# A change to a kernel

A Trainium2 kernel in raw Bass. Each change is traced through the code before it is run; then its result is given, and at the end why.

## The inputs

The reference program's inputs, by name, type and shape:

~~~text
r_dense: float32 [2048, 13]
r_sparse_idx: int32 [2048, 26]
L0_rec_emb_tables: float32 [26, 12500, 64]
L0_rec_dw1: float32 [13, 64]
L0_rec_db1: float32 [64]
L0_rec_dw2: float32 [64, 64]
L0_rec_db2: float32 [64]
L0_rec_ow1: float32 [2079, 512]
L0_rec_ob1: float32 [512]
L0_rec_ow2: float32 [512, 256]
L0_rec_ob2: float32 [256]
L0_rec_ow3: float32 [256, 128]
L0_rec_ob3: float32 [128]
L0_rec_ow4: float32 [128, 1]
L0_rec_ob4: float32 [1]
~~~

## The kernel

This version passes the check below.

~~~python
from contextlib import ExitStack
import numpy as np
import concourse.bass as bass
from concourse import mybir
F32 = mybir.dt.float32
I32 = mybir.dt.int32
U32 = mybir.dt.uint32
ALU = mybir.AluOpType
ACT = mybir.ActivationFunctionType
P = 128
GROUPS = [(0, 4), (4, 8), (8, 12), (12, 13)]
HALVES = [(0, 8), (8, 13)]
BATCHES = [(0, 4), (4, 8), (8, 12), (12, 15), (15, 16)]
def kernel_body(
    nc: bass.Bass,
    dense_t: bass.AP,
    idx: bass.AP,
    first: bass.AP,
    table: bass.AP,
    dw1: bass.AP,
    dw2: bass.AP,
    ow1: bass.AP,
    ow1_pairs: bass.AP,
    ow2: bass.AP,
    ow3: bass.AP,
    ow4: bass.AP,
    biases: bass.AP,
    ident: bass.AP,
    out: bass.AP,
    V: int,
):
    ND, B = dense_t.shape
    D = dw1.shape[1]
    H1, H2, H3 = ow1.shape[1], ow2.shape[1], ow3.shape[1]
    TILES = B // P
    NF = idx.shape[2]
    NP = NF // 2
    SLOTS = NF + 1
    NDELTA = (SLOTS - 1) // 2
    NPAIR = SLOTS * NDELTA
    QUAD = 32
    PC = 3
    PR = ow1_pairs.shape[0] // PC
    M1, M2 = H1 // P, H2 // P
    CHUNK = 512
    RING = 4
    NG = len(GROUPS)
    N = max(b - a for a, b in BATCHES) * P
    SETS = P // QUAD
    HALF = QUAD // 2
    GCOLS = SETS * SLOTS
    assert PR * PC >= NPAIR + 1 and PR <= P and 2 * D == P and H3 == P and H1 == CHUNK and GROUPS[-1][1] == NP
    assert TILES == BATCHES[-1][1] == 16
    with ExitStack() as ctx:
        def sb(name, shape, dt=F32):
            return ctx.enter_context(nc.sbuf_tensor(name, shape, dt))
        def psum(name, shape):
            return ctx.enter_context(nc.psum_tensor(name, shape, F32))
        def sem(name):
            return ctx.enter_context(nc.semaphore(name))
        tr_ps = psum("tr_ps", [P, 2, CHUNK])
        gram_ps = psum("gram_ps", [P, SETS, CHUNK])
        l1_ps = [psum(f"l1_ps{i}", [P, CHUNK]) for i in range(2)]
        first_sb = sb("first_sb", [P, 2, NF], I32)
        idx_raw = sb("idx_raw", [P, TILES, NF], I32)
        wrap = sb("wrap", [P, TILES, NF])
        idx_f = sb("idx_f", [P, TILES, NF])
        rows = sb("rows", [P, TILES, NF], U32)
        emb = sb("emb", [P, RING, NP, 2 * D])
        feat = [sb(f"feat{i}", [P, NP, P]) for i in range(2)]
        slots = [sb(f"slots{i}", [D, QUAD, SETS, QUAD]) for i in range(2)]
        gram_c = sb("gram_c", [P, QUAD, SLOTS])
        gram_b = [sb(f"gram_b{i}", [P, SLOTS + NDELTA, QUAD]) for i in range(2)]
        pairs_b = [sb(f"pairs_b{i}", [P, PC * PR]) for i in range(2)]
        pairs = [sb(f"pairs{i}", [PR, PC, P]) for i in range(2)]
        dense_sb = sb("dense_sb", [ND, B])
        dense_h = sb("dense_h", [D, B])
        dense_e = sb("dense_e", [D, B])
        dw1_sb = sb("dw1_sb", [ND, D])
        dw2_sb = sb("dw2_sb", [D, D])
        w1_sb = sb("w1_sb", [P, NP, H1])
        w1d_sb = sb("w1d_sb", [D, H1])
        w1p_sb = sb("w1p_sb", [PR, PC, H1])
        w2_sb = sb("w2_sb", [P, M1, H2])
        w3_sb = sb("w3_sb", [P, M2, H3])
        w4_sb = sb("w4_sb", [P, 1])
        bias_sb = sb("bias_sb", [P, 6])
        ident_sb = sb("ident_sb", [P, P])
        h1 = [sb(f"h1_{i}", [P, H1]) for i in range(2)]
        h1t = [sb(f"h1t{i}", [P, M1, N]) for i in range(2)]
        h2 = sb("h2", [P, M2, N])
        h3 = sb("h3", [P, N])
        y = sb("y", [1, B])
        OB2, OB3, DB1, DB2, OB4 = 0, M2, M2 + 1, M2 + 2, M2 + 3
        first_in = sem("first_in")
        idx_in = sem("idx_in")
        dense_w_in = sem("dense_w_in")
        ident_in = sem("ident_in")
        w1_in = [sem(f"w1_in{n}") for n in range(NG)]
        w1x_in = sem("w1x_in")
        w234_in = sem("w234_in")
        gathered = [[sem(f"gathered{r}_{n}") for n in range(NG)] for r in range(RING)]
        out_stored = sem("out_stored")
        idx_step = sem("idx_step")
        rows_in = sem("rows_in")
        consts_in = sem("consts_in")
        dense1_done = sem("dense1_done")
        dense2_done = sem("dense2_done")
        dense_h_ready = sem("dense_h_ready")
        dense_e_ready = sem("dense_e_ready")
        transposed = sem("transposed")
        feat_act = sem("feat_act")
        feat_dve = sem("feat_dve")
        dense_slot = sem("dense_slot")
        slots_act = sem("slots_act")
        slots_dve = sem("slots_dve")
        gram_done = sem("gram_done")
        gram_act = sem("gram_act")
        gram_dve = sem("gram_dve")
        gram_turned = sem("gram_turned")
        gram_ext = sem("gram_ext")
        pairs_picked = sem("pairs_picked")
        pairs_turned = sem("pairs_turned")
        pairs_in = sem("pairs_in")
        l1_done = sem("l1_done")
        h1_ready = sem("h1_ready")
        h1_turned = sem("h1_turned")
        h1t_ready = sem("h1t_ready")
        l2_done = sem("l2_done")
        l3_done = sem("l3_done")
        l4_done = sem("l4_done")
        upper_out = sem("upper_out")
        w1_dram = ow1[D:D + NP * P, :].rearrange("(k p) n -> p k n", p=P)
        block = ctx.enter_context(nc.Block())
        LOOP = TILES - 1
        def stage(t):
            b, s = divmod(t - 6, 4)
            return (b, s) if b >= 0 else (None, None)
        def upper_cols(b):
            return (BATCHES[b][1] - BATCHES[b][0]) * P
        def features_of(t):
            if t == 12:
                return [(11, 0, 14), (12, 0, 5)]
            if t == 13:
                return [(12, 5, 14), (13, 0, 10)]
            return [(t - 1, 0, 14)] if t >= 1 else []
        @block.sync
        def _(sp):
            sp.dma_start(first_sb[:], first).then_inc(first_in, 16)
            sp.dma_start(ident_sb[:], ident).then_inc(ident_in, 16)
            for n, (a, b) in enumerate(GROUPS):
                sp.dma_start(w1_sb[:, a:b, :], w1_dram[:, a:b, :]).then_inc(w1_in[n], 16)
            sp.dma_start(w1d_sb[:], ow1[0:D, :]).then_inc(w1x_in, 16)
            sp.dma_start(w1p_sb[:], ow1_pairs.rearrange("(c r) n -> r c n", r=PR)).then_inc(w1x_in, 16)
            sp.dma_start(w2_sb[:], ow2.rearrange("(k p) n -> p k n", p=P)).then_inc(w234_in, 16)
            sp.dma_start(w3_sb[:], ow3.rearrange("(k p) n -> p k n", p=P)).then_inc(w234_in, 16)
            sp.dma_start(w4_sb[:], ow4).then_inc(w234_in, 16)
            for b, (a, e) in enumerate(BATCHES):
                sp.wait_ge(upper_out, 4 * b + 4)
                sp.dma_start(out[a * P:e * P, :].rearrange("b o -> o b"), y[:, a * P:e * P]).then_inc(out_stored, 16)
            sp.wait_ge(out_stored, 16 * len(BATCHES))
        @block.gpsimd
        def _(pool):
            for t in range(TILES):
                pool.wait_ge(rows_in, min(t, 1) + 1)
                if t >= 3:
                    pool.wait_ge(transposed, (t - 3) * NG + 2)
                for n, (a, b) in enumerate(GROUPS):
                    for c in range(2 * a, 2 * b):
                        pool.indirect_dma_start(
                            out=emb[:, t % RING, c // 2, c % 2 * D:(c % 2 + 1) * D], out_offset=None, in_=table,
                            in_offset=bass.IndirectOffsetOnAxis(ap=rows[:, t, c:c + 1], axis=0),
                        ).then_inc(gathered[t % RING][n], 16)
        @block.vector
        def _(dve):
            step = 0
            for a, b in ((0, 1), (1, TILES)):
                if a == 0:
                    dve.wait_ge(first_in, 16)
                    r = first_sb[:, 1:2, :]
                else:
                    dve.wait_ge(idx_in, 16)
                    r = idx_raw[:, a:b, :]
                w, f = wrap[:, a:b, :], idx_f[:, a:b, :]
                base = first_sb[:, 0:1, :].to_broadcast([P, b - a, NF])
                nc.vector.tensor_scalar(w, r, 0.0, float(V), ALU.is_lt, ALU.mult).then_inc(idx_step, 1)
                dve.wait_ge(idx_step, step + 1)
                nc.vector.scalar_tensor_tensor(out=f, in0=r, scalar=float(-V), in1=w,
                                               op0=ALU.max, op1=ALU.add).then_inc(idx_step, 1)
                dve.wait_ge(idx_step, step + 2)
                nc.vector.scalar_tensor_tensor(out=rows[:, a:b, :], in0=f, scalar=float(V - 1), in1=base,
                                               op0=ALU.min, op1=ALU.add).then_inc(rows_in, 1)
                step += 2
            for i in range(2):
                nc.vector.memset(slots[i][:, :, :, SLOTS:QUAD], 0.0).then_inc(consts_in, 1)
                nc.vector.memset(pairs_b[i][:, NPAIR:NPAIR + 1], 1.0).then_inc(consts_in, 1)
                nc.vector.memset(pairs_b[i][:, NPAIR + 1:PC * PR], 0.0).then_inc(consts_in, 1)
            dve.wait_ge(dense_w_in, 4 * 16)
            def evac_features(t, n):
                a, b = GROUPS[n]
                src = tr_ps[:, n % 2, 0:(b - a) * P].rearrange("p (k c) -> p k c", c=P)
                dve.wait_ge(transposed, t * NG + n + 1)
                nc.vector.tensor_copy(feat[t % 2][:, a:b, :], src).then_inc(feat_dve, 1)
            def odd_slots(t, h):
                a, b = HALVES[h]
                src = feat[t % 2][D:P, a:b, :].rearrange("p k (c i) -> p i c k", i=QUAD)
                dve.wait_ge(feat_act, 2 * t + h + 1)
                dve.wait_ge(feat_dve, 2 * t + h + 1)
                nc.vector.tensor_copy(slots[t % 2][:, :, :, NP + a:NP + b], src).then_inc(slots_dve, 1)
            def pairs_copy(t):
                dve.wait_ge(pairs_turned, t + 1)
                nc.vector.tensor_copy(pairs[t % 2][:], tr_ps[0:PR, 0, 0:PC * P].rearrange(
                    "p (c b) -> p c b", b=P)).then_inc(pairs_in, 1)
            def hidden1_turn(t):
                dve.wait_ge(h1_turned, t + 1)
                b = sum(t >= e for _, e in BATCHES)
                c = (t - BATCHES[b][0]) * P
                nc.vector.tensor_copy(h1t[b % 2][:, :, c:c + P],
                                      l1_ps[t % 2][:].rearrange("p (m b) -> p m b", b=P)).then_inc(h1t_ready, 1)
            def gram_copies(t, half):
                dve.wait_ge(gram_done, 2 * t + half + 1)
                for q in (2, 3):
                    src = gram_ps[q * QUAD:(q + 1) * QUAD, :, q * SLOTS:q * SLOTS + (SETS - 1) * GCOLS + SLOTS]
                    src = bass.AP(tensor=src.tensor, offset=src.offset,
                                  ap=[src.ap[0], [CHUNK, SETS], [GCOLS, SETS], [1, SLOTS]])
                    last = nc.vector.tensor_copy(
                        gram_c[q * QUAD:(q + 1) * QUAD, half * HALF:(half + 1) * HALF, :].rearrange(
                            "p (k r) g -> p k r g", r=SETS), src)
                last.then_inc(gram_dve, 1)
            def turn_gram(t):
                dve.wait_ge(gram_act, 2 * t + 2)
                dve.wait_ge(gram_dve, 2 * t + 2)
                if t >= 2:
                    dve.wait_ge(pairs_picked, t - 1)
                nc.vector.transpose(gram_b[t % 2][:, 0:SLOTS, :],
                                    gram_c[:].rearrange("p i g -> p g i")).then_inc(gram_turned, 1)
            def hidden2(b):
                n = upper_cols(b)
                dve.wait_ge(l2_done, 2 * b + 2)
                nc.vector.tensor_scalar(h2[:, 1, 0:n], tr_ps[:, 1, 0:n], bias_sb[:, OB2 + 1:OB2 + 2], 0.0,
                                        ALU.add, ALU.max).then_inc(upper_out, 1)
            for t in range(LOOP):
                if stage(t - 1)[1] == 1:
                    hidden2(stage(t - 1)[0])
                if t >= 2:
                    gram_copies(t - 2, 1)
                evac_features(t, 1)
                if t >= 2:
                    turn_gram(t - 2)
                if 3 <= t <= 12:
                    hidden1_turn(t - 3)
                evac_features(t, 3)
                if t >= 2:
                    pairs_copy(t - 2)
                if t >= 1:
                    gram_copies(t - 1, 0)
                odd_slots(t, 0)
                odd_slots(t, 1)
                if t in (12, 13):
                    hidden1_turn(t - 2)
            gram_copies(13, 1)
            turn_gram(13)
            hidden1_turn(12)
            gram_copies(14, 0)
            gram_copies(14, 1)
            turn_gram(14)
            evac_features(15, 1)
            pairs_copy(13)
            pairs_copy(14)
            hidden1_turn(13)
            evac_features(15, 3)
            odd_slots(15, 0)
            odd_slots(15, 1)
            hidden1_turn(14)
            hidden2(2)
            gram_copies(15, 0)
            gram_copies(15, 1)
            turn_gram(15)
            hidden2(3)
            pairs_copy(15)
            hidden1_turn(15)
            hidden2(4)
        @block.scalar
        def _(act):
            act.dma_start(idx_raw[:], idx).then_inc(idx_in, 16)
            act.dma_start(bias_sb[:], biases).then_inc(dense_w_in, 16)
            act.dma_start(dense_sb[:], dense_t).then_inc(dense_w_in, 16)
            act.dma_start(dw1_sb[:], dw1).then_inc(dense_w_in, 16)
            act.dma_start(dw2_sb[:], dw2).then_inc(dense_w_in, 16)
            act.wait_ge(dense_w_in, 4 * 16)
            for c in range(B // CHUNK):
                cols = slice(c * CHUNK, (c + 1) * CHUNK)
                act.wait_ge(dense1_done, c + 1)
                nc.scalar.activation(dense_h[:, cols], gram_ps[0:D, c, :], ACT.Relu,
                                     bias=bias_sb[0:D, DB1:DB1 + 1]).then_inc(dense_h_ready, 1)
            for c in range(B // CHUNK):
                cols = slice(c * CHUNK, (c + 1) * CHUNK)
                act.wait_ge(dense2_done, c + 1)
                nc.scalar.activation(dense_e[:, cols], gram_ps[0:D, c, :], ACT.Relu,
                                     bias=bias_sb[0:D, DB2:DB2 + 1]).then_inc(dense_e_ready, 1)
            act.wait_ge(dense_e_ready, B // CHUNK)
            def evac_features(t, n):
                a, b = GROUPS[n]
                src = tr_ps[:, n % 2, 0:(b - a) * P].rearrange("p (k c) -> p k c", c=P)
                act.wait_ge(transposed, t * NG + n + 1)
                nc.scalar.copy(feat[t % 2][:, a:b, :], src).then_inc(feat_act, 1)
            def even_slots(t, h):
                a, b = HALVES[h]
                src = feat[t % 2][0:D, a:b, :].rearrange("p k (c i) -> p i c k", i=QUAD)
                act.wait_ge(feat_act, 2 * t + h + 1)
                act.wait_ge(feat_dve, 2 * t + h + 1)
                nc.scalar.copy(slots[t % 2][:, :, :, a:b], src).then_inc(slots_act, 1)
            def gram_copies(t, half):
                act.wait_ge(gram_done, 2 * t + half + 1)
                for q in (0, 1):
                    src = gram_ps[q * QUAD:(q + 1) * QUAD, :, q * SLOTS:q * SLOTS + (SETS - 1) * GCOLS + SLOTS]
                    src = bass.AP(tensor=src.tensor, offset=src.offset,
                                  ap=[src.ap[0], [CHUNK, SETS], [GCOLS, SETS], [1, SLOTS]])
                    last = nc.scalar.copy(
                        gram_c[q * QUAD:(q + 1) * QUAD, half * HALF:(half + 1) * HALF, :].rearrange(
                            "p (k r) g -> p k r g", r=SETS), src)
                last.then_inc(gram_act, 1)
            def pick_pairs(t):
                act.wait_ge(gram_turned, t + 1)
                g = gram_b[t % 2]
                nc.scalar.copy(g[:, SLOTS:SLOTS + NDELTA, SLOTS - NDELTA:SLOTS],
                               g[:, 0:NDELTA, SLOTS - NDELTA:SLOTS]).then_inc(gram_ext, 1)
                act.wait_ge(gram_ext, t + 1)
                flat = g[:].rearrange("p g f -> p (g f)")
                src = bass.AP(tensor=flat.tensor, offset=flat.offset + QUAD,
                              ap=[flat.ap[0], [QUAD + 1, SLOTS], [QUAD, NDELTA]])
                nc.scalar.copy(pairs_b[t % 2][:, 0:NPAIR].rearrange("p (s d) -> p s d", d=NDELTA), src).then_inc(
                    pairs_picked, 1)
            def hidden1(t):
                act.wait_ge(l1_done, t + 1)
                nc.scalar.activation(h1[t % 2][:], l1_ps[t % 2][:], ACT.Relu).then_inc(h1_ready, 1)
            def hidden2(b):
                n = upper_cols(b)
                act.wait_ge(l2_done, 2 * b + 1)
                nc.scalar.activation(h2[:, 0, 0:n], tr_ps[:, 1, 0:n], ACT.Relu,
                                     bias=bias_sb[:, OB2:OB2 + 1]).then_inc(upper_out, 1)
            def hidden3(b):
                n = upper_cols(b)
                act.wait_ge(l3_done, b + 1)
                nc.scalar.activation(h3[:, 0:n], tr_ps[:, 1, 0:n], ACT.Relu,
                                     bias=bias_sb[:, OB3:OB3 + 1]).then_inc(upper_out, 1)
            def result(b):
                n, c = upper_cols(b), BATCHES[b][0] * P
                act.wait_ge(l4_done, b + 1)
                nc.scalar.activation(y[0:1, c:c + n], tr_ps[0:1, 1, 0:n], ACT.Identity,
                                     bias=bias_sb[0:1, OB4:OB4 + 1]).then_inc(upper_out, 1)
            def dense_slots(t):
                nc.scalar.copy(slots[t % 2][:, :, :, NF], dense_e[:, t * P:(t + 1) * P].rearrange(
                    "p (c i) -> p i c", i=QUAD)).then_inc(dense_slot, 1)
            for t in range(LOOP):
                b, s = stage(t - 1)
                if s == 0:
                    hidden2(b)
                elif s == 2:
                    hidden3(b)
                elif s == 3:
                    result(b)
                if t >= 2:
                    gram_copies(t - 2, 1)
                evac_features(t, 0)
                evac_features(t, 2)
                if t >= 2:
                    pick_pairs(t - 2)
                if t >= 1:
                    gram_copies(t - 1, 0)
                dense_slots(t)
                even_slots(t, 0)
                even_slots(t, 1)
                if t >= 2:
                    hidden1(t - 2)
            gram_copies(13, 1)
            pick_pairs(13)
            gram_copies(14, 0)
            gram_copies(14, 1)
            pick_pairs(14)
            hidden2(2)
            evac_features(15, 0)
            hidden1(13)
            hidden1(14)
            evac_features(15, 2)
            dense_slots(15)
            even_slots(15, 0)
            even_slots(15, 1)
            gram_copies(15, 0)
            hidden3(2)
            result(2)
            gram_copies(15, 1)
            hidden2(3)
            pick_pairs(15)
            hidden1(15)
            hidden3(3)
            result(3)
            hidden2(4)
            hidden3(4)
            result(4)
        @block.tensor
        def _(pe):
            pe.wait_ge(dense_w_in, 4 * 16)
            for c in range(B // CHUNK):
                nc.tensor.matmul(gram_ps[0:D, c, :], dw1_sb[:], dense_sb[:, c * CHUNK:(c + 1) * CHUNK],
                                 start=True, stop=True).then_inc(dense1_done, 1)
            for c in range(B // CHUNK):
                pe.wait_ge(dense_h_ready, c + 1)
                nc.tensor.matmul(gram_ps[0:D, c, :], dw2_sb[:], dense_h[:, c * CHUNK:(c + 1) * CHUNK],
                                 start=True, stop=True).then_inc(dense2_done, 1)
            pe.wait_ge(ident_in, 16)
            pe.wait_ge(consts_in, 6)
            pe.wait_ge(dense_e_ready, B // CHUNK)
            def transposes(t, n):
                a, b = GROUPS[n]
                if 2 * t + n // 2 > 0:
                    pe.wait_ge((feat_act, feat_dve)[n % 2], 2 * t + n // 2)
                if n == 0 and t >= 3:
                    pe.wait_ge(pairs_in, min(t - 2, 13))
                if n == 1 and stage(t - 1)[0] is not None:
                    pe.wait_ge(upper_out, 4 * stage(t - 1)[0] + stage(t - 1)[1] + 1)
                pe.wait_ge(gathered[t % RING][n], (t // RING + 1) * 32 * (b - a))
                for k in range(a, b):
                    last = nc.tensor.transpose(tr_ps[:, n % 2, (k - a) * P:(k - a + 1) * P], emb[:, t % RING, k, :],
                                               ident_sb[:])
                last.then_inc(transposed, 1)
            def turn_pairs(t, evacuated):
                pe.wait_ge(feat_act, evacuated)
                if t >= 1:
                    pe.wait_ge(pairs_in, t)
                pe.wait_ge(pairs_picked, t + 1)
                for c in range(PC):
                    mm = nc.tensor.transpose(tr_ps[0:PR, 0, c * P:(c + 1) * P],
                                             pairs_b[t % 2][:, c * PR:(c + 1) * PR], ident_sb[:])
                mm.then_inc(pairs_turned, 1)
            def gram(t, half):
                if half == 0:
                    pe.wait_ge(dense_slot, t + 1)
                    pe.wait_ge(slots_act, 2 * t + 2)
                    pe.wait_ge(slots_dve, 2 * t + 2)
                if 2 * t + half > 0:
                    pe.wait_ge(gram_act, 2 * t + half)
                    pe.wait_ge(gram_dve, 2 * t + half)
                for i in range(half * HALF, (half + 1) * HALF):
                    k, r = i % HALF // SETS, i % SETS
                    mm = nc.tensor.matmul(gram_ps[:, k, r * GCOLS:(r + 1) * GCOLS], slots[t % 2][:, i].rearrange("p c f -> p (c f)"),
                                          slots[t % 2][:, i, :, 0:SLOTS],
                                          start=True, stop=True)
                mm.then_inc(gram_done, 1)
            def features1(t, a, b):
                for n in range(a, b):
                    if n == 0:
                        if t == 0:
                            pe.wait_ge(w1x_in, 32)
                            for w in w1_in:
                                pe.wait_ge(w, 16)
                        if t >= 2:
                            pe.wait_ge(h1t_ready, t - 1)
                        nc.tensor.matmul(l1_ps[t % 2][:], dense_e[:, t * P:(t + 1) * P], w1d_sb[:],
                                         start=True, stop=False)
                    else:
                        if n in (1, 9):
                            pe.wait_ge(feat_act, 2 * t + 1 + n // 9)
                            pe.wait_ge(feat_dve, 2 * t + 1 + n // 9)
                        nc.tensor.matmul(l1_ps[t % 2][:], feat[t % 2][:, n - 1, :], w1_sb[:, n - 1, :],
                                         start=False, stop=False)
            def pairs1(t):
                pe.wait_ge(pairs_in, t + 1)
                for c in range(PC):
                    mm = nc.tensor.matmul(l1_ps[t % 2][:], pairs[t % 2][:, c, :], w1p_sb[:, c, :],
                                          start=False, stop=c == PC - 1)
                mm.then_inc(l1_done, 1)
            def turn_hidden1(t):
                pe.wait_ge(h1_ready, t + 1)
                for m in range(M1):
                    mm = nc.tensor.transpose(l1_ps[t % 2][:, m * P:(m + 1) * P], h1[t % 2][:, m * P:(m + 1) * P],
                                             ident_sb[:])
                mm.then_inc(h1_turned, 1)
            def upper(b, s, newest):
                n = upper_cols(b)
                pe.wait_ge(feat_dve, 2 * newest + 2)
                if b + s > 0:
                    pe.wait_ge(upper_out, 4 * b + s)
                if s == 0:
                    pe.wait_ge(h1t_ready, BATCHES[b][1])
                    if b == 0:
                        pe.wait_ge(w234_in, 48)
                if s in (0, 1):
                    for k in range(M1):
                        mm = nc.tensor.matmul(tr_ps[:, 1, 0:n], w2_sb[:, k, s * P:(s + 1) * P], h1t[b % 2][:, k, 0:n],
                                              start=(k == 0), stop=(k == M1 - 1))
                    mm.then_inc(l2_done, 1)
                elif s == 2:
                    for k in range(M2):
                        mm = nc.tensor.matmul(tr_ps[:, 1, 0:n], w3_sb[:, k, :], h2[:, k, 0:n],
                                              start=(k == 0), stop=(k == M2 - 1))
                    mm.then_inc(l3_done, 1)
                else:
                    nc.tensor.matmul(tr_ps[0:1, 1, 0:n], w4_sb[:], h3[:, 0:n], start=True, stop=True).then_inc(l4_done, 1)
            for t in range(LOOP - 1):
                transposes(t, 0)
                transposes(t, 1)
                if 3 <= t <= 12:
                    turn_hidden1(t - 3)
                transposes(t, 2)
                transposes(t, 3)
                if t >= 1:
                    gram(t - 1, 0)
                if t >= 2:
                    turn_pairs(t - 2, 2 * t + 2)
                    pairs1(t - 2)
                for n, (u, a, b) in enumerate(features_of(t)):
                    if n == 0:
                        features1(u, a, a + 5)
                        gram(t - 1, 1)
                        features1(u, a + 5, b)
                    else:
                        turn_hidden1(t - 2)
                        features1(u, a, b)
                if stage(t)[0] is not None:
                    upper(*stage(t), t)
            transposes(14, 0)
            transposes(14, 1)
            transposes(14, 2)
            transposes(14, 3)
            gram(13, 0)
            turn_pairs(12, 30)
            pairs1(12)
            features1(13, 10, 14)
            gram(13, 1)
            turn_hidden1(12)
            features1(14, 0, 7)
            gram(14, 0)
            features1(14, 7, 14)
            gram(14, 1)
            upper(2, 0, 14)
            transposes(15, 0)
            transposes(15, 1)
            turn_pairs(13, 31)
            pairs1(13)
            turn_pairs(14, 31)
            pairs1(14)
            turn_hidden1(13)
            features1(15, 0, 9)
            pe.wait_ge(pairs_in, 15)
            transposes(15, 2)
            transposes(15, 3)
            features1(15, 9, 14)
            turn_hidden1(14)
            upper(2, 1, 15)
            gram(15, 0)
            upper(2, 2, 15)
            upper(2, 3, 15)
            gram(15, 1)
            upper(3, 0, 15)
            upper(3, 1, 15)
            turn_pairs(15, 32)
            pairs1(15)
            upper(3, 2, 15)
            turn_hidden1(15)
            upper(3, 3, 15)
            for s in range(4):
                upper(4, s, 15)
def pair_rows(slots, deltas, emb_of_slot):
    n = len(emb_of_slot)
    number = {}
    for f in range(n):
        for g in range(f + 1, n):
            number[f, g] = len(number)
    order = []
    for s in range(slots):
        for d in range(1, deltas + 1):
            f, g = emb_of_slot[s], emb_of_slot[(s + d) % slots]
            order.append(number[min(f, g), max(f, g)])
    return order
def kernel(**inputs):
    import numpy as _np
    import concourse.bacc as _bacc
    from concourse import mybir as _mybir
    from concourse.bass_utils import run_bass_kernel_spmd as _run
    x = {k.removeprefix("L0_rec_"): _np.asarray(v) for k, v in inputs.items()}
    NF, V, D = x["emb_tables"].shape
    B = x["r_dense"].shape[0]
    NP, SLOTS = NF // 2, NF + 1
    tiles = B // P
    idx = x["r_sparse_idx"].reshape(tiles, P, NF).transpose(1, 0, 2)
    emb_of_slot = [2 * k + 1 for k in range(NP)] + [2 * k + 2 for k in range(NP)] + [0]
    ow1_pairs = _np.zeros((3 * 118, x["ow1"].shape[1]), _np.float32)
    ow1_pairs[0:351] = x["ow1"][SLOTS * D:][_np.array(pair_rows(SLOTS, NF // 2, emb_of_slot))]
    ow1_pairs[351] = x["ob1"]
    biases = _np.zeros((P, 6), _np.float32)
    biases[:, 0:2] = x["ob2"].reshape(2, P).T
    biases[:, 2] = x["ob3"]
    biases[0:D, 3] = x["db1"]
    biases[0:D, 4] = x["db2"]
    biases[0, 5] = x["ob4"][0]
    base = _np.tile(_np.arange(NF, dtype=_np.int32) * V, (P, 1))
    arrays = {
        "dense_t_dram": x["r_dense"].T,
        "idx_dram": idx,
        "first_dram": _np.stack([base, idx[:, 0]], axis=1),
        "table_dram": x["emb_tables"].reshape(NF * V, D),
        "dw1_dram": x["dw1"],
        "dw2_dram": x["dw2"],
        "ow1_dram": x["ow1"],
        "ow1_pairs_dram": ow1_pairs,
        "ow2_dram": x["ow2"],
        "ow3_dram": x["ow3"],
        "ow4_dram": x["ow4"],
        "biases_dram": biases,
        "ident_dram": _np.eye(P, dtype=_np.float32),
    }
    arrays = {k: _np.ascontiguousarray(v) for k, v in arrays.items()}
    nc = _bacc.Bacc("TRN2", target_bir_lowering=False, num_devices=1)
    args = [nc.dram_tensor(k, a.shape, _mybir.dt.from_np(a.dtype), kind="ExternalInput").ap()
            for k, a in arrays.items()]
    args.append(nc.dram_tensor("out_dram", (B, 1), F32, kind="ExternalOutput").ap())
    kernel_body(nc, *args, V)
    r = _run(nc, [arrays], core_ids=[0])
    return r.results[0]["out_dram"]
~~~

## The check

Each version is built for the chip and then run in the instruction-level simulator with its race detector on. The run must end, and the outputs must be finite and agree with the reference within bounds. A version can fail by a data race, a semaphore race, a deadlock, NaN or inf, wrong values, a read of memory that it has not written, or a refusal by the build. The simulator fills memory that was never written with NaN and refuses most reads of bytes that still belong to an earlier tile. The race detector takes semaphore waits and drains, with what follows from them, as order. Queue order serves between TensorE's matmuls and transposes, except in the row-tile case below; on another engine it does not order a compute instruction's write after an earlier compute instruction's read, whatever the distance. It also counts as data races, when nothing orders them, two engines on one PSUM bank and 32-partition quadrant, reads included; two matmuls from different row tiles of one tiling mode into one bank and quadrant; and two Pool instructions in which different Q7 cores both read or both write the same 16 partitions, the cores being counted from each operand's start partition. A wait on an engine's compute instruction covers its earlier compute instructions. Most reads of SBUF or PSUM bytes last written under another tensor's name are refused, padding included.

## Change 1, to the kernel above

~~~diff
--- before.py
+++ after.py
@@ -9,7 +9,6 @@
 ACT = mybir.ActivationFunctionType
 P = 128
 GROUPS = [(0, 4), (4, 8), (8, 12), (12, 13)]
-HALVES = [(0, 8), (8, 13)]
 BATCHES = [(0, 4), (4, 8), (8, 12), (12, 15), (15, 16)]
 def kernel_body(
     nc: bass.Bass,
@@ -68,7 +67,7 @@
         rows = sb("rows", [P, TILES, NF], U32)
         emb = sb("emb", [P, RING, NP, 2 * D])
         feat = [sb(f"feat{i}", [P, NP, P]) for i in range(2)]
-        slots = [sb(f"slots{i}", [D, QUAD, SETS, QUAD]) for i in range(2)]
+        slots = [sb(f"slots{i}", [P, HALF, SETS, QUAD]) for i in range(2)]
         gram_c = sb("gram_c", [P, QUAD, SLOTS])
         gram_b = [sb(f"gram_b{i}", [P, SLOTS + NDELTA, QUAD]) for i in range(2)]
         pairs_b = [sb(f"pairs_b{i}", [P, PC * PR]) for i in range(2)]
@@ -138,12 +137,10 @@
             return (b, s) if b >= 0 else (None, None)
         def upper_cols(b):
             return (BATCHES[b][1] - BATCHES[b][0]) * P
+        LEAD = {8: 3, 9: 6, 10: 9, 11: 12, 12: 14}
         def features_of(t):
-            if t == 12:
-                return [(11, 0, 14), (12, 0, 5)]
-            if t == 13:
-                return [(12, 5, 14), (13, 0, 10)]
-            return [(t - 1, 0, 14)] if t >= 1 else []
+            behind = (t - 1, LEAD.get(t - 1, 0), 14)
+            return [behind, (t, 0, LEAD[t])] if t in LEAD else [behind]
         @block.sync
         def _(sp):
             sp.dma_start(first_sb[:], first).then_inc(first_in, 16)
@@ -201,12 +198,13 @@
                 src = tr_ps[:, n % 2, 0:(b - a) * P].rearrange("p (k c) -> p k c", c=P)
                 dve.wait_ge(transposed, t * NG + n + 1)
                 nc.vector.tensor_copy(feat[t % 2][:, a:b, :], src).then_inc(feat_dve, 1)
-            def odd_slots(t, h):
-                a, b = HALVES[h]
-                src = feat[t % 2][D:P, a:b, :].rearrange("p k (c i) -> p i c k", i=QUAD)
-                dve.wait_ge(feat_act, 2 * t + h + 1)
-                dve.wait_ge(feat_dve, 2 * t + h + 1)
-                nc.vector.tensor_copy(slots[t % 2][:, :, :, NP + a:NP + b], src).then_inc(slots_dve, 1)
+            def odd_slots(t):
+                dve.wait_ge(feat_act, 2 * t + 2)
+                dve.wait_ge(feat_dve, 2 * t + 2)
+                for h in range(2):
+                    src = feat[t % 2][D:P].rearrange("p k (c h j) -> p h j c k", h=2, j=HALF)[:, h]
+                    last = nc.vector.tensor_copy(slots[t % 2][h * D:(h + 1) * D, :, :, NP:2 * NP], src)
+                last.then_inc(slots_dve, 1)
             def pairs_copy(t):
                 dve.wait_ge(pairs_turned, t + 1)
                 nc.vector.tensor_copy(pairs[t % 2][:], tr_ps[0:PR, 0, 0:PC * P].rearrange(
@@ -220,12 +218,11 @@
             def gram_copies(t, half):
                 dve.wait_ge(gram_done, 2 * t + half + 1)
                 for q in (2, 3):
-                    src = gram_ps[q * QUAD:(q + 1) * QUAD, :, q * SLOTS:q * SLOTS + (SETS - 1) * GCOLS + SLOTS]
-                    src = bass.AP(tensor=src.tensor, offset=src.offset,
-                                  ap=[src.ap[0], [CHUNK, SETS], [GCOLS, SETS], [1, SLOTS]])
-                    last = nc.vector.tensor_copy(
-                        gram_c[q * QUAD:(q + 1) * QUAD, half * HALF:(half + 1) * HALF, :].rearrange(
-                            "p (k r) g -> p k r g", r=SETS), src)
+                    rows_q = slice(q * QUAD, (q + 1) * QUAD)
+                    src = gram_ps[rows_q, :, 0:SETS * GCOLS].rearrange(
+                        "p (h k) (r c g) -> p h k r c g", h=2, r=SETS, c=SETS)[:, :, :, :, q, :]
+                    dst = gram_c[rows_q].rearrange("p (h w k r) g -> p h w k r g", h=2, w=2, k=2)[:, :, half]
+                    last = nc.vector.tensor_copy(dst, src)
                 last.then_inc(gram_dve, 1)
             def turn_gram(t):
                 dve.wait_ge(gram_act, 2 * t + 2)
@@ -239,7 +236,7 @@
                 dve.wait_ge(l2_done, 2 * b + 2)
                 nc.vector.tensor_scalar(h2[:, 1, 0:n], tr_ps[:, 1, 0:n], bias_sb[:, OB2 + 1:OB2 + 2], 0.0,
                                         ALU.add, ALU.max).then_inc(upper_out, 1)
-            for t in range(LOOP):
+            for t in range(LOOP - 1):
                 if stage(t - 1)[1] == 1:
                     hidden2(stage(t - 1)[0])
                 if t >= 2:
@@ -247,36 +244,41 @@
                 evac_features(t, 1)
                 if t >= 2:
                     turn_gram(t - 2)
-                if 3 <= t <= 12:
+                if 3 <= t <= 8:
                     hidden1_turn(t - 3)
                 evac_features(t, 3)
                 if t >= 2:
                     pairs_copy(t - 2)
                 if t >= 1:
                     gram_copies(t - 1, 0)
-                odd_slots(t, 0)
-                odd_slots(t, 1)
-                if t in (12, 13):
+                odd_slots(t)
+                if t >= 8:
                     hidden1_turn(t - 2)
+            gram_copies(12, 1)
+            turn_gram(12)
+            gram_copies(13, 0)
             gram_copies(13, 1)
+            evac_features(14, 1)
             turn_gram(13)
+            evac_features(14, 3)
+            pairs_copy(12)
+            odd_slots(14)
             hidden1_turn(12)
+            pairs_copy(13)
             gram_copies(14, 0)
+            hidden2(2)
             gram_copies(14, 1)
             turn_gram(14)
             evac_features(15, 1)
-            pairs_copy(13)
             pairs_copy(14)
             hidden1_turn(13)
             evac_features(15, 3)
-            odd_slots(15, 0)
-            odd_slots(15, 1)
+            odd_slots(15)
             hidden1_turn(14)
-            hidden2(2)
             gram_copies(15, 0)
+            hidden2(3)
             gram_copies(15, 1)
             turn_gram(15)
-            hidden2(3)
             pairs_copy(15)
             hidden1_turn(15)
             hidden2(4)
@@ -304,21 +306,21 @@
                 src = tr_ps[:, n % 2, 0:(b - a) * P].rearrange("p (k c) -> p k c", c=P)
                 act.wait_ge(transposed, t * NG + n + 1)
                 nc.scalar.copy(feat[t % 2][:, a:b, :], src).then_inc(feat_act, 1)
-            def even_slots(t, h):
-                a, b = HALVES[h]
-                src = feat[t % 2][0:D, a:b, :].rearrange("p k (c i) -> p i c k", i=QUAD)
-                act.wait_ge(feat_act, 2 * t + h + 1)
-                act.wait_ge(feat_dve, 2 * t + h + 1)
-                nc.scalar.copy(slots[t % 2][:, :, :, a:b], src).then_inc(slots_act, 1)
+            def even_slots(t):
+                act.wait_ge(feat_act, 2 * t + 2)
+                act.wait_ge(feat_dve, 2 * t + 2)
+                for h in range(2):
+                    src = feat[t % 2][0:D].rearrange("p k (c h j) -> p h j c k", h=2, j=HALF)[:, h]
+                    last = nc.scalar.copy(slots[t % 2][h * D:(h + 1) * D, :, :, 0:NP], src)
+                last.then_inc(slots_act, 1)
             def gram_copies(t, half):
                 act.wait_ge(gram_done, 2 * t + half + 1)
                 for q in (0, 1):
-                    src = gram_ps[q * QUAD:(q + 1) * QUAD, :, q * SLOTS:q * SLOTS + (SETS - 1) * GCOLS + SLOTS]
-                    src = bass.AP(tensor=src.tensor, offset=src.offset,
-                                  ap=[src.ap[0], [CHUNK, SETS], [GCOLS, SETS], [1, SLOTS]])
-                    last = nc.scalar.copy(
-                        gram_c[q * QUAD:(q + 1) * QUAD, half * HALF:(half + 1) * HALF, :].rearrange(
-                            "p (k r) g -> p k r g", r=SETS), src)
+                    rows_q = slice(q * QUAD, (q + 1) * QUAD)
+                    src = gram_ps[rows_q, :, 0:SETS * GCOLS].rearrange(
+                        "p (h k) (r c g) -> p h k r c g", h=2, r=SETS, c=SETS)[:, :, :, :, q, :]
+                    dst = gram_c[rows_q].rearrange("p (h w k r) g -> p h w k r g", h=2, w=2, k=2)[:, :, half]
+                    last = nc.scalar.copy(dst, src)
                 last.then_inc(gram_act, 1)
             def pick_pairs(t):
                 act.wait_ge(gram_turned, t + 1)
@@ -350,9 +352,11 @@
                 nc.scalar.activation(y[0:1, c:c + n], tr_ps[0:1, 1, 0:n], ACT.Identity,
                                      bias=bias_sb[0:1, OB4:OB4 + 1]).then_inc(upper_out, 1)
             def dense_slots(t):
-                nc.scalar.copy(slots[t % 2][:, :, :, NF], dense_e[:, t * P:(t + 1) * P].rearrange(
-                    "p (c i) -> p i c", i=QUAD)).then_inc(dense_slot, 1)
-            for t in range(LOOP):
+                src = dense_e[:, t * P:(t + 1) * P].rearrange("p (c h j) -> p h j c", h=2, j=HALF)
+                for h in range(2):
+                    last = nc.scalar.copy(slots[t % 2][h * D:(h + 1) * D, :, :, NF], src[:, h])
+                last.then_inc(dense_slot, 1)
+            for t in range(LOOP - 1):
                 b, s = stage(t - 1)
                 if s == 0:
                     hidden2(b)
@@ -369,32 +373,39 @@
                 if t >= 1:
                     gram_copies(t - 1, 0)
                 dense_slots(t)
-                even_slots(t, 0)
-                even_slots(t, 1)
+                even_slots(t)
                 if t >= 2:
                     hidden1(t - 2)
+            gram_copies(12, 1)
+            pick_pairs(12)
+            gram_copies(13, 0)
             gram_copies(13, 1)
+            result(1)
+            evac_features(14, 0)
+            evac_features(14, 2)
+            dense_slots(14)
+            even_slots(14)
+            hidden1(12)
             pick_pairs(13)
+            hidden1(13)
             gram_copies(14, 0)
+            hidden2(2)
             gram_copies(14, 1)
             pick_pairs(14)
-            hidden2(2)
             evac_features(15, 0)
-            hidden1(13)
             hidden1(14)
+            hidden3(2)
+            result(2)
             evac_features(15, 2)
             dense_slots(15)
-            even_slots(15, 0)
-            even_slots(15, 1)
+            even_slots(15)
+            hidden2(3)
             gram_copies(15, 0)
-            hidden3(2)
-            result(2)
             gram_copies(15, 1)
-            hidden2(3)
             pick_pairs(15)
-            hidden1(15)
             hidden3(3)
             result(3)
+            hidden1(15)
             hidden2(4)
             hidden3(4)
             result(4)
@@ -436,16 +447,18 @@
             def gram(t, half):
                 if half == 0:
                     pe.wait_ge(dense_slot, t + 1)
-                    pe.wait_ge(slots_act, 2 * t + 2)
-                    pe.wait_ge(slots_dve, 2 * t + 2)
+                    pe.wait_ge(slots_act, t + 1)
+                    pe.wait_ge(slots_dve, t + 1)
                 if 2 * t + half > 0:
                     pe.wait_ge(gram_act, 2 * t + half)
                     pe.wait_ge(gram_dve, 2 * t + half)
-                for i in range(half * HALF, (half + 1) * HALF):
-                    k, r = i % HALF // SETS, i % SETS
-                    mm = nc.tensor.matmul(gram_ps[:, k, r * GCOLS:(r + 1) * GCOLS], slots[t % 2][:, i].rearrange("p c f -> p (c f)"),
-                                          slots[t % 2][:, i, :, 0:SLOTS],
-                                          start=True, stop=True)
+                for j in range(half * HALF // 2, (half + 1) * HALF // 2):
+                    for h in range(2):
+                        x = slots[t % 2][h * D:(h + 1) * D, j]
+                        bank, r = 2 * h + j // SETS % 2, j % SETS
+                        mm = nc.tensor.matmul(gram_ps[:, bank, r * GCOLS:(r + 1) * GCOLS],
+                                              x.rearrange("p c f -> p (c f)"), x[:, :, 0:SLOTS],
+                                              start=True, stop=True)
                 mm.then_inc(gram_done, 1)
             def features1(t, a, b):
                 for n in range(a, b):
@@ -500,7 +513,7 @@
             for t in range(LOOP - 1):
                 transposes(t, 0)
                 transposes(t, 1)
-                if 3 <= t <= 12:
+                if 3 <= t <= 8:
                     turn_hidden1(t - 3)
                 transposes(t, 2)
                 transposes(t, 3)
@@ -509,35 +522,42 @@
                 if t >= 2:
                     turn_pairs(t - 2, 2 * t + 2)
                     pairs1(t - 2)
-                for n, (u, a, b) in enumerate(features_of(t)):
-                    if n == 0:
-                        features1(u, a, a + 5)
-                        gram(t - 1, 1)
-                        features1(u, a + 5, b)
-                    else:
-                        turn_hidden1(t - 2)
-                        features1(u, a, b)
+                if 1 <= t <= 12:
+                    u, a, b = features_of(t)[0]
+                    features1(u, a, min(a + 5, b))
+                    gram(t - 1, 1)
+                    features1(u, min(a + 5, b), b)
+                if t >= 8:
+                    if t == 13:
+                        gram(12, 1)
+                    turn_hidden1(t - 2)
+                for u, a, b in features_of(t)[1:]:
+                    features1(u, a, b)
                 if stage(t)[0] is not None:
                     upper(*stage(t), t)
+            features1(13, 0, 14)
+            gram(13, 0)
+            gram(13, 1)
             transposes(14, 0)
             transposes(14, 1)
             transposes(14, 2)
             transposes(14, 3)
-            gram(13, 0)
             turn_pairs(12, 30)
             pairs1(12)
-            features1(13, 10, 14)
-            gram(13, 1)
             turn_hidden1(12)
-            features1(14, 0, 7)
+            features1(14, 0, 8)
+            turn_pairs(13, 30)
+            pairs1(13)
+            features1(14, 8, 14)
             gram(14, 0)
-            features1(14, 7, 14)
+            upper(2, 0, 14)
+            upper(2, 1, 14)
             gram(14, 1)
-            upper(2, 0, 14)
+            upper(2, 2, 14)
             transposes(15, 0)
+            upper(2, 3, 14)
+            pe.wait_ge(upper_out, 12)
             transposes(15, 1)
-            turn_pairs(13, 31)
-            pairs1(13)
             turn_pairs(14, 31)
             pairs1(14)
             turn_hidden1(13)
@@ -545,20 +565,17 @@
             pe.wait_ge(pairs_in, 15)
             transposes(15, 2)
             transposes(15, 3)
+            turn_hidden1(14)
             features1(15, 9, 14)
-            turn_hidden1(14)
-            upper(2, 1, 15)
+            upper(3, 0, 15)
             gram(15, 0)
-            upper(2, 2, 15)
-            upper(2, 3, 15)
+            upper(3, 1, 15)
             gram(15, 1)
-            upper(3, 0, 15)
-            upper(3, 1, 15)
+            upper(3, 2, 15)
+            upper(3, 3, 15)
             turn_pairs(15, 32)
             pairs1(15)
-            upper(3, 2, 15)
             turn_hidden1(15)
-            upper(3, 3, 15)
             for s in range(4):
                 upper(4, s, 15)
 def pair_rows(slots, deltas, emb_of_slot):
~~~

### Trace

1. The hunks in order.
- Constants: `HALVES` is removed.
- `slots` becomes `[P, HALF, SETS, QUAD]`, with two D-row halves stacked.
- `features_of` is driven by `LEAD`.
- `odd_slots`/`even_slots` make two copies and one increment per tile.
- `gram_copies` gets a new source and destination split `(h w k r)`.
- The DVE and ACT loops run `LOOP - 1` trips with new tails (gram_c, tr_ps, l1_ps, h1t).
- `dense_slots` makes two copies.
- `gram` uses K=64 row halves into banks `2 * h + j // SETS % 2`, and its thresholds become `t + 1`.
- The PE loop and tail are reordered for `turn_hidden1`, `features1`, `gram`, `upper` and `transposes`.

2. Does the slot layout keep the values? A batch column is c*32 + h*16 + j. `even_slots` reads `"p k (c h j) -> p h j c k"` and writes rows h*64.. at [j, c, 0:13]. `odd_slots` writes columns 13:26 and `dense_slots` writes column 26. The memsets fill 27:32 on all 128 partitions, and `consts_in` still reaches 6. Every byte read by the stationary `p c f` view is written under the name `slots`.

3. Is the gram index right? With j = w*8 + k*4 + r, matmul (j, h) goes to bank 2h + k, columns r*108. The copy reads `(h k)` banks and picks c = q. The destination is i = h*16 + w*8 + k*4 + r with w = half. Example: j=13, h=1, half 1 gives bank 3, r=1, i = 16+8+4+1 = 29, which agrees. 4*108 = 432 columns fit one 512-column bank.

4. Do the two row tiles meet in a bank? h=0 writes banks 0 and 1 of `gram_ps`, h=1 writes banks 2 and 3. The earlier dense matmuls in those banks are closed by `pe.wait_ge(dense_e_ready, B // CHUNK)`. No bank is shared by rows 0-63 and rows 64-127. The last matmul's increment covers the earlier ones.

5. Operand legality: the new gram views have four free dims as written (h, k, r, g). In the source h and k have a common step of 512 and join; in the destination k, r, g are contiguous. The Trainium skill (SBUF page) describes a 4-D layout of step/count pairs with the partitions apart, so four fit. A small doubt stays for the build.

6. Semaphore counts: `slots_act` and `slots_dve` reach t + 1 after tile t, and `gram(t, 0)` waits for t + 1. For tile 0 that is 1, for tile 15 it is 16.

7. Do the features cover 14 parts each? t=8 does (7,0,14) and (8,0,3); t=9 does (8,3,14) and (9,0,6); t=10 does (9,6,14) and (10,0,9); t=11 does (10,9,14) and (11,0,12); t=12 does (11,12,14) and (12,0,14). At t=13 there are none. The tail does 13 whole, 14 as 0-8 and 8-14, 15 as 0-9 and 9-14. Complete.

8. Can `features1(t, 0)` start on l1_ps? It waits for `h1t_ready` t-1. At t=8 the PE turns tiles 5 and 6, and DVE copies both in that trip, so 7 is reached before (8,0). At t=13 tile 11 is turned and `features1(13, 0)` waits for 12. DVE and ACT need only earlier PE work to get there. No cycle.

9. Does the tail reach `transposes(14, 1)`? It waits for `upper_out` 8, which `result(1)` gives after ACT `gram_copies(13, 1)`. PE has issued `gram(13, 1)` before it, and ACT `pick_pairs(12)` needs `gram_turned` 13, given by DVE `turn_gram(12)` after its `gram_copies(12, 1)`. This proceeds. For tile 15 the added `pe.wait_ge(upper_out, 12)` closes bank 1 after `result(2)`.

10. Is gram_c safe to overwrite? `turn_gram(t)` reads all of gram_c on DVE, and the next `gram_copies(t + 1, 0)` writes it. For ACT, `pick_pairs(t)` waits for `gram_turned` first. For DVE in a middle trip, t=7: `turn_gram(5)`, then `pairs_copy(5)` waits for `pairs_turned` 6, whose PE transpose waited for `pairs_picked` 6, and ACT reached that after `gram_turned` 6. Then `gram_copies(6, 0)` is ordered.

11. In the old tail, DVE ran `turn_gram(13)`, `hidden1_turn(12)`, `gram_copies(14, 0)`. There `hidden1_turn(12)` raised `h1t_ready` to 13, `features1(14, 0, 7)` waited for 13 and `gram(14, 0)` came after it on PE. So `gram_done` 29 covered the turn.

12. The new DVE tail is `gram_copies(12, 1)`, `turn_gram(12)`, `gram_copies(13, 0)`. Nothing stands between the last two but `dve.wait_ge(gram_done, 27)`. Does that wait cover the turn? `gram_done` 27 comes from `gram(13, 0)`. Its waits are `dense_slot` 14, `slots_act` 14 and `slots_dve` 14 (all from trip 13), and `gram_act` 26 and `gram_dve` 26. The value `gram_dve` 26 is set by DVE `gram_copies(12, 1)`, one instruction before the turn.

13. Earlier PE waits might cover it. `features1(13, 0, 14)` waits for `h1t_ready` 12, set by `hidden1_turn(11)` in DVE trip 13, before the turn, and for feat counts 27 and 28, also from trip 13. `upper(1, 3, 13)` waits for `feat_dve` 28 and `upper_out` 7. `turn_hidden1(11)` waits for `h1_ready` 12 from ACT trip 13. The first PE wait that needs `gram_turned` 13 is `turn_pairs(12, 30)`, after `gram(13, 0)`, `gram(13, 1)` and the tile 14 transposes.

14. So `turn_gram(12)` reads gram_c rows 64-127 and DVE `gram_copies(13, 0)` writes the same rows (i = 0..7 and 16..23) with no semaphore or drain between them. The check states that queue order on this engine does not order a write after an earlier read. The DVE `gram_copies(13, 1)` has the same exposure, as `gram(13, 1)` adds only `gram_act`/`gram_dve` 27.

15. The remaining turns: `turn_gram(13)` is followed by `pairs_copy(13)` before `gram_copies(14, 0)`, and `turn_gram(14)` by `pairs_copy(14)` before `gram_copies(15, 0)`. Both are covered through `pairs_picked`.

16. Weighing: layout, indices, banks, counts and progress hold. The four-dim views leave a slight build doubt. The missing order of step 14 is fixed in the program and exists on every schedule, so the race detector is expected to report a write to gram_c against the transpose's read.

Verdict before the run: it fails with a data race (chance of passing: 7 in 100).

### Result

The version failed with a data race.

~~~text
RaceCondition: Single-core race (core 0)
WRITE(gram_c) without proper synchronization with prior op READ(gram_c) which is DVE instruction #159, but this WRITE is only synchronized with DVE instructions through #158.
Prior Instruction I-1665 : DVE StreamTranspose wait:S[pairs_picked]>=11 out=[dt.float32@gram_b0_set:[[1280, 128], [1, 864]]] in=[dt.float32@gram_c_set:[[864, 128], [1, 27], [27, 32]]]  update:S[gram_turned]++1
Current Instruction I-1667 : DVE TensorCopy wait:S[gram_done]>=27 out=[dt.float32@gram_c_set+55296:[[864, 32], [432, 2], [1, 216]]] in=[dt.float32@gram_ps_set+131126:[[2048, 32], [512, 4], [108, 4], [1, 27]]] 
~~~

## Trying a fix

Steps 12 to 14 found this: #159 is `turn_gram(12)`, I-1667 the write of `gram_copies(13, 0)`, whose 27 covers DVE only to #158. The turn must be waited on. Separately, ACT's `hidden1(14)` before `hidden3(2)` closes a cycle with PE's `upper(2, 3, 14)`; it has to follow `result(2)`.

~~~diff
--- before.py
+++ after.py
@@ -257,4 +257,5 @@
             gram_copies(12, 1)
             turn_gram(12)
+            dve.wait_ge(gram_turned, 13)
             gram_copies(13, 0)
             gram_copies(13, 1)
@@ -394,7 +395,7 @@
             pick_pairs(14)
             evac_features(15, 0)
-            hidden1(14)
             hidden3(2)
             result(2)
+            hidden1(14)
             evac_features(15, 2)
             dense_slots(15)
~~~

Tile 12's turn raises `gram_turned` to 13, so the new wait orders both tile 13 copies after it. The race hid a deadlock: `hidden1(14)` needs `l1_done` 15 from `pairs1(14)`, which PE issues after `upper(2, 3, 14)`; that waits for `upper_out` 11 from `hidden3(2)`, queued behind `hidden1(14)`. After the move, ACT reaches 11 and 12 first. No count changes. Another race in the reordered tail remains the small risk. Chance of passing: 88 in 100.

The patched version passed the check.

The run confirms the two hunks together; neither was tested alone, and the patched version was not run on a chip. The patch cures the race with real order: one DVE wait between the turn and the next copy. The move takes `hidden1(14)` out of the cycle. Given up is the earlier place of `hidden1(14)` on ACT.

## Why change 1 failed

The deciding rule is the check's: queue order on this engine does not order a write after an earlier read. In the passing kernel, `pairs_copy(12)` stood between the turn and the copy and carried the order through `pairs_picked`.

By the Trainium skill's VectorE model, this write is held: the last SBUF output started in quadrant 0 and this one starts in quadrant 2, so it starts only after the transpose has finished. By that model only the checker objects to this pair, and for it the added wait only quiets the check (not run).

The second fault, which no run showed by itself, follows from another rule: a wait blocks everything queued behind it on its engine. A producer behind a wait that depends on that producer is never reached. This deadlock would hang a chip too (not run). In the passing kernel PE had no `upper(2, 3, ...)` ahead of `pairs1(14)`, so `hidden1(14)` could stand before `hidden3(2)`.

The trace in hindsight. Steps 12 to 14 decided it, with the exact pair.

Step 13 is false: "The first PE wait that needs `gram_turned` 13 is `turn_pairs(12, 30)`". `gram(13, 1)` waits earlier for `gram_act` 27, which ACT raises after `pick_pairs(12)`.

Step 14 is false: `gram_copies(13, 1)` "has the same exposure". `gram_dve` 27 is raised after the turn on DVE and covers it.

Step 16 is false: "progress hold". The trace missed the deadlock through `hidden1(14)`, which no step follows; the patched version does not have it.

The message shows the merged access patterns, which settles step 5's build doubt.

To carry over. When instructions are reordered, check for each write that reuses a buffer which wait or drain covers the last reads, also those on the same engine (TensorE's queue order excepted), and follow each cross-engine wait through what is queued ahead of its producer.
